# A change to a kernel

A Trainium2 kernel in raw Bass. Each change is traced through the code before it is run; then its result is given, and at the end why.

## The kernel

This version passes the check below. Parts that the changes do not touch are left out, as marked.

~~~python
from contextlib import ExitStack
import numpy as np
import concourse.bass as bass
from concourse import mybir
F32 = mybir.dt.float32
BF16 = mybir.dt.bfloat16
F32R = mybir.dt.float32r
U32 = mybir.dt.uint32
ALU = mybir.AluOpType
ACT = mybir.ActivationFunctionType
AX = mybir.AxisListType
P = 128
B = 32
D = 192
NPATCH, NTXT = 196, 77
S = 1 + NPATCH + NTXT
# ... lines 17 to 29 left out
NX = 4
N = B * S
CAP = N // NX
COLS = 2 * B + NG
FLAT = 3 * B
UNIT = 9
ROWS = 256
CT = (N + NX * (ROWS - 1)) // ROWS
UT = (N - CAP + NX * (ROWS - 1)) // ROWS
FIXED = -(-N // ROWS)
DEPTH = 4
TILES = -(-(CT + UT) // DEPTH) * DEPTH
# ... lines 42 to 53 left out
CONSTS = dict(valid=COLS, ids=COLS, away=COLS, seg=NX * COLS, seg9=NX * UNIT, seg96=NX * FLAT, quarter=4, rank=NX, base=2 * NX,
              kth=KTH, tile=TILES, rows=TILES, lane=1, one=2 * NX)
CWIDTH = sum(CONSTS.values())
# ... lines 57 to 70 left out
        for use, lag in uses:
# ... lines 72 to 74 left out
GEN, RND = ordinals(STEADY), ordinals(ROUNDS)
RORDER = list(RND)
class Turn:
    def __init__(self, t):
        self.t = t
        self.new, self.pre, self.mid, self.at, self.fin, self.end = (item(k, t) for k in range(6))
        self.tail = {k: item(str(k), t) for k in (0, 1, 7, 8, 9, 10, 11, 12)}
class Routed:
    def __init__(self, sb):
        self.consts = sb("route_consts", [P, CWIDTH])
        self.c, at = {}, 0
        for name, n in CONSTS.items():
            self.c[name] = self.consts[:, at:at + n]
            at += n
        self.before = sb("before", [P, P])
        self.ones = sb("ones", [P, P])
        self.ident = sb("ident", [P, P])
        self.by_token = sb("by_token", [P, COLS, NE])
        self.OH = sb("OH", [P, 2, NX, COLS])
        self.key = sb("key", [P, NX, COLS])
        self.pmax = sb("pmax", [P, COLS, 2])
        self.meta = sb("meta", [P, 2, COLS, 2])
        self.pos = sb("pos", [P, 2, COLS], U32)
        self.cnt = sb("cnt", [P, NX])
        self.counts = sb("counts", [P, 2 * NX])
        self.more = sb("more", [P, 2 * NX, KTH])
        self.nt = sb("nt", [P, 2 * NX])
        self.skip = sb("skip", [P, 2 * NX])
        self.first = sb("first", [P, 2 * NX])
        self.used = sb("used", [P, 2 * NX + 1])
        self.past = sb("past", [P, EARLY, NX - 1])
        self.tex = sb("tex", [P, EARLY])
        self.wrow = sb("wrow", [P, TILES], U32)
        self.lrow = sb("lrow", [P, TILES], U32)
        self.srow = sb("srow", [P, CT - FIXED], U32)
        self.stage = sb("stage", [P, 2, GROUP, RW])
        self.pad = sb("pad", [P, RW])
        self.padpos = sb("padpos", [P, 2, NX], U32)
class Handed:
    def __init__(self, sem):
        self.sorted_out = [sem(f"sorted_out{i}") for i in range(2)]
        self.pads_out = sem("pads_out")
        self.staged, self.ready = [sem(f"staged{i}") for i in range(2)], sem("stage_ready")
        self.pos_ready = sem("pos_ready")
        self.left = sem("left")
# ... lines 120 to 124 left out
def place_tiles(dve, K, done, ne, lo, hi, past, moved, tex, start):
# ... lines 126 to 130 left out
    done(dve.tensor_tensor(past, tile, each(K.first[:, 0:nj]), ALU.is_ge))
    done(dve.tensor_reduce(tex, past, AX.X, ALU.add))
    done(dve.tensor_scalar(K.wrow[:, lo:hi], tex, float(P), C["lane"], ALU.mult, ALU.add))
    done(dve.tensor_tensor(moved, past, each(K.skip[:, 0:nj]), ALU.mult))
    done(dve.tensor_reduce(tex, moved, AX.X, ALU.add))
    if start:
        done(dve.scalar_tensor_tensor(tex, bc(K.used[:, 0:1], [P, m]), float(ROWS), tex, ALU.mult, ALU.add))
# ... lines 138 to 144 left out
def staged_by(n):
    return sum(16 * (GROUP if m % GROUP < GROUP - 1 else GROUP + 3) for m in range(n % 2, n + 1, 2))
# ... lines 147 to 174 left out
def attention(nc, block, sem, H, A, K, rows_d, sorted_d, list_d, out):
    ctx = ExitStack()
    with ctx:
        def sb(name, shape, dt=F32):
            return ctx.enter_context(nc.sbuf_tensor(name, shape, dt))
# ... lines 180 to 248 left out
        x_in = sems("x_in", 2)
# ... lines 250 to 272 left out
        first = ((w_emb, "w_emb"), (base, "base"), (biasb, "biasb"), (ident, "ident"))
        loads = ((w_qkv, "w_qkv"), (cosw, "cosw"), (sinw, "sinw"), (masks, "masks"), (tmask_f, "tmask"), (w_o, "w_o"), (w_r, "w_r"),
                 (K.consts, "rconsts"), (K.before, "before"))
# ... lines 276 to 292 left out
        def _(sp):
            def load_x(b):
                sp.dma_start(xT[b % 2][:], A["xT"][b]).then_inc(x_in[b % 2], 16)
# ... lines 296 to 300 left out
            for t in map(Turn, range(TURNS)):
# ... lines 302 to 311 left out
                if t.t == 0:
                    load_x(0)
                    for dst, src in first:
# ... lines 315 to 383 left out
        def _(pe):
            pe.wait_ge(first_in, 16 * len(first))
# ... lines 386 to 393 left out
            def fill_round(use, i):
                if RND[use, i]:
                    last, b = RORDER[RND[use, i] - 1]
                    if last[0] == "S":
                        pe.wait_ge(exps, JG * b + int(last[1]) + 1)
                    else:
                        pe.wait_ge(r_emptied, 4 * b + 1 + ("M0", "M1", "M2", "T").index(last))
            def embed(b, k):
                if k == 0:
                    pe.wait_ge(x_in[b % 2], 16 * (b // 2 + 1))
# ... lines 404 to 485 left out
            def rank(u):
# ... lines 487 to 489 left out
                pe.matmul(g[:, 0:n], K.before[:], mine, start=True, stop=True)
# ... lines 491 to 689 left out
        def _(pool):
# ... lines 691 to 721 left out
            def send(t, k):
                n = staging(t)
                if n is not None:
                    send_staged(pool, K, H, sorted_d, n, k)
            for t in map(Turn, range(TURNS)):
# ... lines 727 to 738 left out
                send(t.t, 0)
                if t.at is not None:
                    causal(t.at, 0)
                send(t.t, 1)
# ... lines 743 to 748 left out
                send(t.t, 2)
# ... lines 750 to 775 left out
        def _(dve):
# ... lines 777 to 786 left out
            dve.wait_ge(first_in, 16 * len(first))
# ... lines 788 to 795 left out
            def done(ins):
                nonlocal made
                made += 1
                ins.then_inc(steps, 1)
                return made
# ... lines 801 to 904 left out
            def pads():
                for half in range(2):
                    dve.tensor_scalar(K.padpos[:, half, :], K.cnt[:], float(half * P), C["lane"], ALU.add, ALU.add).then_inc(pos_ready, 1)
            def early_tiles():
                then(dve.tensor_tensor(K.counts[:, 0:NX], K.cnt[:], C["base"][:, 0:NX], ALU.subtract))
                then(dve.tensor_scalar(K.counts[:, 0:NX], K.counts[:, 0:NX], float(1 - ROWS), None, ALU.add))
                count_tiles(dve, K, then, NX)
                dve.tensor_scalar(K.skip[:, 0:NX], K.nt[:, 0:NX], -float(ROWS), float(RN), ALU.mult, ALU.add)
                dve.memset(K.used[:], 0.0)
                then(dve.tensor_tensor_scan(K.first[:, 0:NX], C["one"][:, 0:NX], K.nt[:, 0:NX], 0.0, ALU.mult, ALU.add))
                place_tiles(dve, K, then, NX, 0, EARLY, K.past[:], K.past[:], K.tex[:], 0)
                then(dve.tensor_scalar(K.first[:, 0:NX], K.first[:, 0:NX], float(EARLY), None, ALU.min))
                dve.tensor_copy(K.used[:, 0:1], K.first[:, 0:1])
                then(dve.tensor_tensor(K.used[:, 1:NX], K.first[:, 1:NX], K.first[:, 0:NX - 1], ALU.subtract))
            for t in map(Turn, range(TURNS)):
# ... lines 920 to 1008 left out
                    g = take("RTt", t.tail[10])
                    emptied("RTt", t.tail[10], dve.tensor_copy(by_token[:, UNIT * t.tail[10] + UNIT - 1, :], g[:, 0:NE]))
                if t.tail[7] is not None:
                    if t.tail[7]:
                        dve.wait_ge(g_filled[bank("ATt", t.tail[7] - 1)], nth("ATt", t.tail[7] - 1))
                    divide("UTt", t.tail[7], 2, attt[:])
                if t.end is not None:
                    g = take("RT", t.end)
                    c = UNIT * (t.end // 4) + 2 * (t.end % 4)
                    emptied("RT", t.end, dve.tensor_copy(by_token[:, c:c + 2, :].rearrange("p c e -> p (c e)"), g[:, 0:2 * NE]))
                if t.tail[10] is not None:
                    dve.wait_ge(g_emptied[bank("RTt", t.tail[10])], nth("RTt", t.tail[10]))
                    soften(t.tail[10])
                if t.tail[11] is not None:
                    choose(t.tail[11])
                if t.tail[12] is not None:
                    position(t.tail[12])
                if t.tail[12] == NG - 1:
                    pads()
                if t.t == 4 * (NG - 2) + 13:
                    early_tiles()
                if t.tail[0] is not None:
                    g = t.tail[0]
                    if g:
                        dve.wait_ge(rrt_ready, g)
                    rotate("QKt", g, 2, ropeAt[:], ropeBt[:])
                g = (t.t + 1) // 4
                if t.t % 4 == 3 and g < NG:
# ... lines 1037 to 1048 stand in the diff
        return Tile(self.quad + (self.i + 1) // DEPTH, (self.i + 1) % DEPTH)
    def at_least(self, n):
        return self.number is None or self.number >= n
    def sorted(self):
        return self.number is not None and self.number < FIXED
    def both(self):
        return self.number is not None and FIXED <= self.number < CT
    def gathers(self):
        return (self.quad - len(range(self.i, FIXED, DEPTH))) * 32 + 32
    def lists(self):
        return (self.quad - len(range(self.i, FIXED, DEPTH))) * 16 + 16
# ... lines 1060 to 1085 stand in the diff
        def sb(name, shape, dt=F32):
            return ctx.enter_context(nc.sbuf_tensor(name, shape, dt))
        def ps(name):
            return ctx.enter_context(nc.psum_tensor(name, [P, 512], F32))
        def sems(name, n=DEPTH):
            return [sem(f"{name}{i}") for i in range(n)]
        C, eye, OH, key = K.c, K.ident, K.OH, K.key
        T = sb("T", [P, NX])
        cand = sb("cand", [P, NX])
        step = sb("step", [P, 1])
        gain = sb("gain", [P, NX])
        part = sb("part", [P, NX])
        need = sb("need", [P, NX])
        flag = sb("flag", [P, NX, COLS])
        tie = sb("tie", [P, NX, COLS])
        tie96 = sb("tie96", [P, NX, FLAT])
        run96 = sb("run96", [P, NX, FLAT])
        rk96 = sb("rk96", [P, NX, FLAT])
        mine96 = sb("mine96", [P, NX, NG, 4])
        run_ = sb("run", [P, NX, COLS])
        rk = sb("rk", [P, NX, COLS])
        posf = sb("posf", [P, COLS])
        drop = sb("drop", [P, COLS])
        wrow, lrow, counts, first = K.wrow, K.lrow, K.counts, K.first
        past = sb("late_past", [P, TILES - EARLY, 2 * NX - 1])
# ... lines 1111 to 1117 stand in the diff
        turns = sb("turns", [1, CT + 1 - FIXED], U32)
        warm = sb("warm", [P, 1])
        L = sb("L", [P, TILES * 4])
        gid = [sb(f"gid{i}", [P, 2], U32) for i in range(2)]
        sid = [sb(f"sid{i}", [P, 2], U32) for i in range(DEPTH)]
        W = [sb(f"W{i}", [P, WCOLS]) for i in range(DEPTH)]
        X = [sb(f"X{i}", [P, 2, RW]) for i in range(DEPTH)]
        base = [sb(f"base_rows{i}", [P, 2, D]) for i in range(DEPTH)]
        XH = [sb(f"XH{i}", [P, 2 * ROWS], F32R) for i in range(2)]
        XL = [sb(f"XL{i}", [P, ROWS], F32R) for i in range(2)]
        Wh = [sb(f"Wh{i}", [P, 2 * FF], F32R) for i in range(2)]
        Wl = [sb(f"Wl{i}", [P, 2 * FF], F32R) for i in range(2)]
        Gl = [sb(f"Gl{i}", [P, FC, ROWS]) for i in range(2)]
        Yb = sb("Yb", [P, 2, D])
        Y = [sb(f"Y{i}", [P, 2, D]) for i in range(DEPTH)]
        xt_ps, in_col, of_col = (ps(f"{x}_ps") for x in ("xt", "in_col", "of_col"))
        y_ps = [ps(f"y_ps{i}") for i in range(2)]
        h_ps = [ps(f"h_ps{i}") for i in range(3)]
        cnt_ps = in_col[:, 448:448 + NX]
        v = sem("v_steps")
        part_ready, counted = sem("part_ready"), sem("counted")
        ranks_in, ranks_out = sem("ranks_in"), sem("ranks_out")
        placed, ranked = sem("placed"), sem("ranked")
        cleared = sem("cleared")
        sorted_out, spread_out, merged = H.sorted_out, sem("spread_out"), sem("merged")
        list_in = sems("list_in")
        w_in, w2_in = sems("w_in"), sems("w2_in")
        gid_ready, sid_ready = sem("gid_ready"), sem("sid_ready")
        x_in, sorted_in = sems("rows_in"), sems("sorted_in")
        base_in = sems("base_in")
        xt_filled, xh_ready, xt_ready = sem("xt_filled"), sem("xh_ready"), sem("xt_ready")
        wh_ready, wl_ready = sem("wh_ready"), sem("wl_ready")
        h_filled, g_ready = sem("h_filled"), sem("g_ready")
        y_filled, yb_ready, y_ready = sem("y_filled"), sem("yb_ready"), sem("y_ready")
        y_out = sems("y_out")
        apart = {e: sem(f"apart_{i}") for i, e in enumerate((nc.sync.engine, nc.gpsimd.engine))}
        def wait_apart(eng, semaphore, value):
            eng.wait_ge(semaphore, value)
            if not isinstance(value, int):
                eng.sem_inc(apart[eng.engine], 1)
        out_rows = out.rearrange("b s d -> (b s) d")
        all_rows = rows_d.rearrange("b s d -> (b s) d")
# ... lines 1160 to 1170 stand in the diff
        def _(sp):
            def load_w(t):
                row = sp.value_load(wrow[0:1, bass.ds(t.n, 1)], min_val=0, max_val=(2 * NX - 1) * P)
                sp.dma_start(W[t.i][:, 0:W2O], A["experts"][bass.ds(row, P), 0:W2O]).then_inc(w_in[t.i], 16)
                if t.sorted() or t.both():
                    load_sorted(t)
                sp.dma_start(W[t.i][:, W2O:WCOLS], A["experts"][bass.ds(row, P), W2O:WCOLS]).then_inc(w2_in[t.i], 16)
            def load_sorted(t):
                if t.number == 0:
                    for half in range(2):
                        sp.wait_ge(sorted_out[half], 16 * GROUP * len(range(half, GROUP * (NG - 1), 2)))
                if t.number >= DEPTH:
                    sp.wait_ge(sid_ready, t.n - (DEPTH - 1))
                if t.both():
                    row = sp.value_load(K.srow[0:1, t.n - FIXED:t.n - FIXED + 1], min_val=0, max_val=NX * RN)
                else:
                    row = sp.value_load(lrow[0:1, bass.ds(t.n, 1)], min_val=0, max_val=NX * RN - ROWS)
                sp.dma_start(X[t.i][:], sorted_d[bass.ds(row, ROWS), :].rearrange("(p k) c -> p k c", k=2)).then_inc(sorted_in[t.i], 16)
            def load_list(t):
                if t.at_least(FIXED + DEPTH):
                    wait_apart(sp, list_in[t.i], t.lists() - 16)
                row = sp.value_load(lrow[0:1, bass.ds(t.n, 1)], min_val=0, max_val=NX * RN)
                sp.dma_start(L[:, bass.ds(t.n * 4, 4)], list_d[bass.ds(row, ROWS), :].rearrange("(p k) c -> p (k c)", k=2)).then_inc(list_in[t.i], 16)
            def body(t):
                if t.number == 0:
                    for i in range(DEPTH):
                        load_w(Tile(0, i))
                    for n in (UNITS, UNITS + 1):
                        load_stage(sp, K, H, rows_d, n)
                if t.number == 1:
                    load_stage(sp, K, H, rows_d, UNITS + 2)
                if t.at_least(DEPTH):
                    if t.number == EARLY:
                        sp.wait_ge(placed, 1)
                        for half in range(2):
                            sp.wait_ge(sorted_out[half], 16 * GROUP * len(range(half, GROUP * NG, 2)))
                        sp.wait_ge(H.pads_out, 16 * 2 * NX)
                    if t.number == FIXED:
                        sp.wait_ge(spread_out, 16 * COLS)
                    if not t.sorted():
                        load_list(t)
                    wait_apart(sp, y_ready, t.n - (DEPTH - 1))
                    load_w(t)
            tiles(sp, body, load_last, lambda t: None)
        @block.gpsimd
        def _(pool):
            for n in (UNITS, UNITS + 1):
                prepare(pool, K, H, n)
            for k in range(GROUP):
                send_staged(pool, K, H, sorted_d, UNITS, k)
            pool.sem_inc(gid_ready, FIXED)
            def list_ids(t):
                return L[:, bass.ds(t.n * 4, 4)].rearrange("p (k c) -> p k c", c=2)[:, :, 1]
            def list_scales(t):
# ... lines 1225 to 1232 stand in the diff
                    pick(t)
                wait_apart(pool, y_ready, t.n - (DEPTH - 1))
                if t.both():
                    pool.wait_ge(sorted_in[t.i], t.quad * 16 + 16)
                wait_apart(pool, gid_ready, t.n + 1)
                for k in range(2):
                    pool.indirect_dma_start(X[t.i][:, k, 0:RC], None, all_rows, bass.IndirectOffsetOnAxis(gid[t.par][:, k:k + 1], 0),
                                            bounds_check=N - 1, oob_is_err=False).then_inc(x_in[t.i], 16)
            def number(t):
                if t.at_least(DEPTH):
                    wait_apart(pool, y_out[t.i], t.quad * 32)
                if t.sorted() or t.both():
                    pool.wait_ge(sorted_in[t.i], t.quad * 16 + 16)
                ids = X[t.i][:, :, RC + 1] if t.sorted() or t.both() else list_ids(t)
                if t.both():
                    pool.tensor_tensor(X[t.i][:, :, RC], X[t.i][:, :, RC], list_scales(t), ALU.add).then_inc(merged, 1)
                    pool.tensor_tensor(X[t.i][:, :, RC + 1], X[t.i][:, :, RC + 1], list_ids(t), ALU.add).then_inc(merged, 1)
                    pool.wait_ge(merged, 3 * (t.number - FIXED) + 2)
                    pool.tensor_scalar(X[t.i][:, :, RC + 1], X[t.i][:, :, RC + 1], -NOWHERE, None, ALU.add).then_inc(merged, 1)
                    pool.wait_ge(merged, 3 * (t.number - FIXED) + 3)
                pool.tensor_copy(sid[t.i][:], ids).then_inc(sid_ready, 1)
            def fetch(t):
                if t.number is not None and t.number <= CT:
                    if t.number == FIXED:
                        pool.wait_ge(placed, 1)
                        pool.wait_ge(cleared, DEPTH)
                    turned = pool.value_load(turns[0:1, t.number - FIXED:t.number - FIXED + 1], min_val=0, max_val=32)
                    for n in range(t.number - DEPTH, t.number):
                        wait_apart(pool, y_out[n % DEPTH], turned + n // DEPTH * 32)
                number(t)
                wait_apart(pool, sid_ready, t.n + 1)
                for k in range(2):
                    pool.indirect_dma_start(base[t.i][:, k, :], None, out_rows, bass.IndirectOffsetOnAxis(sid[t.i][:, k:k + 1], 0),
                                            bounds_check=N - 1, oob_is_err=False).then_inc(base_in[t.i], 16)
            def send(t):
                wait_apart(pool, y_ready, t.n + 1)
                if not t.based():
                    wait_apart(pool, sid_ready, t.n + 1)
                for k in range(2):
                    pool.indirect_dma_start(out_rows, bass.IndirectOffsetOnAxis(sid[t.i][:, k:k + 1], 0), Y[t.i][:, k, :],
                                            None, bounds_check=N - 1, oob_is_err=False).then_inc(y_out[t.i], 16)
            def body(t):
                if t.number == 1:
                    for k in range(GROUP):
                        send_staged(pool, K, H, sorted_d, UNITS + 1, k)
                if t.number == 2:
                    prepare(pool, K, H, UNITS + 2)
                if t.number == 3:
                    for k in range(GROUP):
                        send_staged(pool, K, H, sorted_d, UNITS + 2, k)
                if t.number is not None and DEPTH <= t.number < DEPTH + NX:
                    if t.number == DEPTH:
                        pool.wait_ge(H.pos_ready, NG + 2)
                    for half in range(2):
                        send_pad(pool, K, sorted_d, half, t.number - DEPTH, H.pads_out)
                if t.number == DEPTH:
                    for x in base:
                        pool.memset(x[:], 0.0).then_inc(cleared, 1)
# ... lines 1291 to 1298 stand in the diff
                        fetch(t.before(2))
                if t.number is not None and t.number < STATIC - 1:
                    if t.number >= FIXED - 1:
                        pick(t.next())
                    if 2 <= t.n < FIXED + 2:
                        number(t.before(2))
                if t.number is not None and SPREAD <= t.number < FIXED - 3:
                    if t.number == SPREAD:
# ... lines 1307 to 1322 stand in the diff
                if t.sorted():
                    pe.wait_ge(sorted_in[t.i], t.quad * 16 + 16)
                else:
                    pe.wait_ge(x_in[t.i], t.gathers())
                if t.at_least(1):
                    pe.wait_ge(xt_ready, t.n)
                for k in range(2):
                    pe.transpose(xt_ps[:, k * P:(k + 1) * P], X[t.i][:, k, 0:P], eye[:])
                    mm = pe.transpose(xt_ps[:, ROWS + k * P:ROWS + (k + 1) * P],
                                      X[t.i][:, k, P:DX], eye[:])
                mm.then_inc(xt_filled, 1)
            def up(t):
                for f in range(FC):
                    if f == 0 or f == FC // 2:
                        pe.wait_ge(wl_ready, t.n * 2 + 1 + f // (FC // 2))
                    if f == 0:
                        pe.wait_ge(xt_ready, t.n + 1)
                    if not (t.number == 0 and f < 3):
                        pe.wait_ge(g_ready, t.n * FC + (f - 2))
                    a, b = slice(f * P, (f + 1) * P), slice(FF + f * P, FF + (f + 1) * P)
                    xa, xl, xb = XH[t.par][:, 0:ROWS], XL[t.par][:], XH[t.par][:, ROWS:2 * ROWS]
                    products = ((Wh, a, xa), (Wh, a, xl), (Wl, a, xa), (Wh, b, xb), (Wl, b, xb))
                    for k, (w, cols, x) in enumerate(products):
                        mm = pe.matmul(h_ps[f % 3][:, 0:ROWS], w[t.par][:, cols], x, start=(k == 0), stop=(k == len(products) - 1))
                    mm.then_inc(h_filled, 1)
            def down(t, k):
                if k == 0:
                    pe.wait_ge(g_ready, t.n * FC + FC)
                    pe.wait_ge(w2_in[t.i], t.quad * 16 + 16)
                    if t.at_least(2):
                        pe.wait_ge(yb_ready, t.n - 1)
                for f in range(FC):
                    mm = pe.matmul(y_ps[t.par][:, k * D:(k + 1) * D], Gl[t.par][:, f, k * P:(k + 1) * P],
                                   W[t.i][:, W2O + f * D:W2O + (f + 1) * D], start=(f == 0), stop=(f == FC - 1))
                if k == 1:
                    mm.then_inc(y_filled, 1)
            def ranks(k, src, n):
                pe.wait_ge(ranks_in, k + 1)
                pe.matmul(in_col[:, 0:n], K.before[:], src, start=True, stop=True)
                pe.matmul(of_col[:, 0:n], K.ones[:], src, start=True, stop=True).then_inc(ranks_out, 1)
            def count(n):
                pe.wait_ge(part_ready, n + 1)
                pe.matmul(cnt_ps, K.ones[:], part[:], start=True, stop=True).then_inc(counted, 1)
            def body(t):
# ... lines 1367 to 1382 stand in the diff
                if not t.opens:
                    down(t.before(1), 0)
                if searching:
                    count(LEAD + TESTS * t.n + 1)
                if not t.opens:
# ... lines 1388 to 1393 stand in the diff
            for k in range(LEAD):
                count(k)
            tiles(pe, body, load_last, finish)
        @block.scalar
        def _(act):
            act = nc.scalar
            act.wait_ge(H.left, 1)
            act.activation(warm[:], eye[:, 0:1], ACT.Gelu)
            def split(t, half):
                if t.at_least(2):
                    act.wait_ge(h_filled, (t.n - 1) * FC)
                act.wait_ge(w_in[t.i], t.quad * 16 + 16)
                act.activation(halves(Wh[t.par], half), halves(W[t.i], half), ACT.Copy).then_inc(wh_ready, 1)
            def turned(t):
                act.wait_ge(xt_filled, t.n + 1)
                if t.at_least(2):
                    act.wait_ge(h_filled, (t.n - 1) * FC)
                act.activation(XH[t.par][:], xt_ps[:], ACT.Copy).then_inc(xh_ready, 1)
            def body(t):
                if t.opens:
                    split(t, 0)
                    split(t, 1)
                    turned(t)
                if t.at_least(2):
                    act.wait_ge(y_filled, t.n - 1)
                for f in range(FC):
                    act.wait_ge(h_filled, t.n * FC + f + 1)
                    act.activation(Gl[t.par][:, f, :], h_ps[f % 3][:, 0:ROWS], ACT.Gelu,
                                   bias=W[t.i][:, B1O + f:B1O + f + 1]).then_inc(g_ready, 1)
                    if not t.closes and f == 2:
                        split(t.next(), 0)
                if not t.closes:
                    turned(t.next())
                    split(t.next(), 1)
            tiles(act, body, load_last, lambda t: None)
        @block.vector
        def _(dve):
            made = 0
            def done(ins):
                nonlocal made
                made += 1
                ins.then_inc(v, 1)
                dve.wait_ge(v, made)
# ... lines 1437 to 1441 left out
            def table(ne, lo, hi):
                count_tiles(dve, K, done, ne)
                done(dve.tensor_tensor(K.skip[:, 0:ne], K.nt[:, 0:ne], K.used[:, 1:ne + 1], ALU.subtract))
                dve.tensor_scalar(K.skip[:, 0:ne], K.skip[:, 0:ne], -float(ROWS), float(RN), ALU.mult, ALU.add)
                done(dve.tensor_tensor(K.nt[:, 0:ne], K.nt[:, 0:ne], K.used[:, 0:ne], ALU.subtract))
                done(dve.tensor_tensor_scan(first[:, 0:ne], C["one"][:, 0:ne], K.nt[:, 0:ne], 0.0, ALU.mult, ALU.add))
# ... lines 1448 to 1468 left out
            def split(t, half):
                dve.wait_ge(wh_ready, t.n * 2 + (half + 1))
                if t.at_least(2):
# ... lines 1472 to 1474 left out
            def finish_tile(t):
                if t.at_least(1):
                    dve.wait_ge(y_ready, t.n)
                dve.wait_ge(y_filled, t.n + 1)
                b2 = W[t.i][:, B2O:B2O + D].rearrange("p (a d) -> p a d", a=1).broadcast_to([P, 2, D])
                dve.tensor_tensor(Yb[:], y_ps[t.par][:, 0:2 * D].rearrange("p (t d) -> p t d", d=D), b2, ALU.add).then_inc(yb_ready, 1)
                if t.at_least(DEPTH):
                    dve.wait_ge(y_out[t.i], t.quad * 32)
                if t.based():
                    dve.wait_ge(base_in[t.i], t.bases())
                dve.wait_ge(yb_ready, t.n + 1)
                for k in range(2):
                    rest = base[t.i][:, k, :] if t.based() else X[t.i][:, k, DX:RC]
                    by = X[t.i][:, k, RC:RC + 1] if t.sorted() or t.both() else L[:, bass.ds(t.n * 4 + 2 * k, 1)]
                    ins = dve.scalar_tensor_tensor(Y[t.i][:, k, :], Yb[:, k, :], by, rest, ALU.mult, ALU.add)
                ins.then_inc(y_ready, 1)
            def test():
                done(dve.tensor_scalar(cand[:], T[:], step[:, 0:1], None, ALU.add))
                done(dve.tensor_tensor(flag[:], key[:], by_e(cand[:]), ALU.is_ge))
                dve.tensor_reduce(part[:], flag[:], AX.X, ALU.add).then_inc(part_ready, 1)
            def take(k):
                dve.wait_ge(counted, k + 1)
                done(dve.tensor_scalar(gain[:], cnt_ps, float(CAP), step[:, 0:1], ALU.is_ge, ALU.mult))
                dve.tensor_scalar(step[:], step[:], 0.5, None, ALU.mult)
                done(dve.tensor_tensor(T[:], T[:], gain[:], ALU.add))
            def ties():
                done(dve.tensor_tensor(flag[:], key[:], by_e(T[:]), ALU.is_gt))
                dve.tensor_reduce(part[:], flag[:], AX.X, ALU.add).then_inc(part_ready, 1)
                done(dve.tensor_tensor(tie[:], key[:], by_e(T[:]), ALU.is_equal))
                done(dve.tensor_tensor(tie[:], tie[:], OH[:, 0], ALU.mult))
                dve.tensor_copy(full96(tie96[:]), full(tie[:]))
                done(dve.tensor_tensor(tails96(tie96[:]), tail(tie[:]), quarter, ALU.mult))
                dve.sem_inc(ranks_in, 1)
            def drops():
                dve.wait_ge(counted, LEAD + TESTS * SEARCH + 1)
                done(dve.tensor_scalar(need[:], cnt_ps, -1.0, float(CAP), ALU.mult, ALU.add))
                dve.wait_ge(ranks_out, 1)
                n = NX * FLAT
                done(dve.tensor_tensor_scan(flat(run96[:]), C["seg96"], of_col[:, 0:n], 0.0, ALU.mult, ALU.add))
                done(dve.tensor_tensor(flat(rk96[:]), flat(run96[:]), of_col[:, 0:n], ALU.subtract))
                done(dve.tensor_tensor(flat(rk96[:]), flat(rk96[:]), in_col[:, 0:n], ALU.add))
                dve.tensor_copy(full(rk[:]), full96(rk96[:]))
                m = mine96[:].rearrange("p e g q -> p (e g) q")
                done(dve.tensor_tensor(m, tails96(rk96[:]), quarter, ALU.mult))
                done(dve.tensor_reduce(whole(rk[:])[:, :, 8], m, AX.X, ALU.add))
                done(dve.tensor_tensor(rk[:], rk[:], by_e(need[:]), ALU.is_ge))
                done(dve.tensor_tensor(rk[:], rk[:], tie[:], ALU.mult))
                done(dve.tensor_tensor(flag[:], key[:], by_e(T[:]), ALU.is_lt))
                done(dve.tensor_tensor(flag[:], flag[:], OH[:, 0], ALU.mult))
                done(dve.tensor_tensor(flag[:], flag[:], rk[:], ALU.add))
                done(dve.tensor_reduce(drop[:], over_e(flag[:]), AX.X, ALU.add))
                done(dve.tensor_tensor(OH[:, 1], OH[:, 1], by_c(drop[:]), ALU.mult))
                dve.sem_inc(ranks_in, 1)
            def unique_rows():
                dve.wait_ge(ranks_out, 2)
                n = NX * COLS
                done(dve.tensor_tensor_scan(flat(run_[:]), C["seg"], of_col[:, 0:n], 0.0, ALU.mult, ALU.add))
                done(dve.tensor_tensor(flat(rk[:]), flat(run_[:]), of_col[:, 0:n], ALU.subtract))
                done(dve.tensor_tensor(flat(rk[:]), flat(rk[:]), in_col[:, 0:n], ALU.add))
                done(dve.tensor_tensor(rk[:], rk[:], by_e(C["base"][:, NX:2 * NX]), ALU.add))
                done(dve.tensor_tensor(rk[:], rk[:], OH[:, 1], ALU.mult))
                done(dve.tensor_reduce(posf[:], over_e(rk[:]), AX.X, ALU.add))
                done(dve.tensor_scalar(drop[:], drop[:], -AWAY, AWAY, ALU.mult, ALU.add))
                done(dve.tensor_tensor(K.pos[:, 1, :], posf[:], drop[:], ALU.add))
                dve.sem_inc(ranked, 1)
            def unique_tiles():
                done(dve.tensor_tensor(counts[:, 0:NX], K.cnt[:], C["base"][:, 0:NX], ALU.subtract))
                done(dve.tensor_copy(counts[:, NX:2 * NX], run_[:, :, COLS - 1]))
                table(2 * NX, EARLY, TILES)
                done(dve.tensor_tensor(rowf[:], tex[:, FIXED - EARLY:TILES - EARLY], C["rows"][:, FIXED - EARLY:TILES - EARLY], ALU.add))
                done(dve.tensor_scalar(lrow[:, FIXED:TILES], rowf[:], float(ROWS - NX * RN), 0.0, ALU.add, ALU.max))
                done(dve.tensor_scalar(K.srow[:], rowf[:, 0:CT - FIXED], float(NX * RN), None, ALU.min))
                done(dve.tensor_tensor(turns_f[:], C["tile"][0:1, FIXED - EARLY:CT + 1 - EARLY],
                                       first[0:1, NX - 1:NX].broadcast_to([1, CT + 1 - FIXED]), ALU.is_equal))
                done(dve.tensor_scalar(turns[:], turns_f[:], 32.0, None, ALU.mult))
                quads = C["tile"][0:1, 0:TILES:DEPTH]
                done(dve.tensor_scalar(first[0:1, 2 * NX - 1:2 * NX], first[0:1, 2 * NX - 1:2 * NX], float(EARLY), None, ALU.add))
# ... lines 1552 to 1558 stand in the diff
                if t.opens:
# ... lines 1560 to 1567 stand in the diff
                    test()
                if not t.closes:
                    split(t.next(), 0)
                if searching:
                    take(LEAD + TESTS * t.n)
                    test()
                if not t.closes:
                    turned(t.next())
                if searching:
                    take(LEAD + TESTS * t.n + 1)
                    test()
                if not t.closes:
                    split(t.next(), 1)
                if not t.opens:
                    finish_tile(t.before(1))
                if t.number == TIES:
                    ties()
                if t.number == DROPS:
                    drops()
                if t.number == PLACE:
                    unique_rows()
                if t.number == PLACE + 1:
                    unique_tiles()
            for k in range(LEAD):
                test()
                take(k)
            tiles(dve, body, load_last, finish_tile)
def build(nc, A, out):
    ctx = ExitStack()
    with ctx:
        K = Routed(lambda name, shape, dt=F32: ctx.enter_context(nc.sbuf_tensor(name, shape, dt)))
        sem = lambda name: ctx.enter_context(nc.semaphore(name))
# ... lines 1600 to 1607 left out
IN_NAMES = ["xT", "txt", "ident", "masks", "tmask", "cosw", "sinw", "base", "biasb", "w_emb", "w_qkv", "w_o", "w_r", "rconsts", "before", "experts"]
def layout(I):
# ... lines 1610 to 1644 left out
    c = dict(valid=valid, ids=np.where(valid, ids, 0), away=np.where(valid, 0.0, AWAY), seg=np.tile(col > 0, (P, NX)),
             seg9=np.tile(np.arange(UNIT) > 0, (P, NX)), seg96=np.tile(np.arange(FLAT) > 0, (P, NX)),
             quarter=lane // SLOT == np.arange(4)[None, :], rank=np.tile(NX - np.arange(NX), (P, 1)),
             base=np.tile(np.concatenate([RN * np.arange(NX), ROWS + RN * np.arange(NX)]), (P, 1)), kth=np.tile(ROWS * np.arange(KTH), (P, 1)),
             tile=np.tile(np.arange(TILES), (P, 1)), rows=np.tile(ROWS * np.arange(TILES), (P, 1)), lane=lane, one=np.ones((P, 2 * NX)))
    o["rconsts"] = np.concatenate([c[k].astype(np.float32) for k in CONSTS], 1)
    o["before"] = (lane < np.arange(P)[None, :]).astype(np.float32)
# ... lines 1652 to 1673 left out
~~~

## The check

Each version is built for the chip and then run in the instruction-level simulator with its race detector on. The run must end, and the outputs must be finite and agree with the reference within bounds. A version can fail by a data race, a semaphore race, a deadlock, NaN or inf, wrong values, a read of memory that it has not written, or a refusal by the build. The simulator fills memory that was never written with NaN and refuses most reads of bytes that still belong to an earlier tile. The race detector takes semaphore waits and drains, with what follows from them, as order. Queue order serves between TensorE's matmuls and transposes, except in the row-tile case below; on another engine it does not order a compute instruction's write after an earlier compute instruction's read, whatever the distance. It also counts as data races, when nothing orders them, two engines on one PSUM bank and 32-partition quadrant, reads included; two matmuls from different row tiles of one tiling mode into one bank and quadrant; and two Pool instructions in which different Q7 cores both read or both write the same 16 partitions, the cores being counted from each operand's start partition. A wait on an engine's compute instruction covers its earlier compute instructions. Most reads of SBUF or PSUM bytes last written under another tensor's name are refused, padding included.

## Change 1, to the kernel above

~~~diff
--- before.py
+++ after.py
@@ -1037,12 +1037,11 @@
                     aggr(LN1T, 1, norm_tail(g))
                     scale_tail(g)
 class Tile:
-    def __init__(self, quad, i, since=None):
-        self.since = since
+    def __init__(self, quad, i):
         self.quad, self.i, self.n, self.par = quad, i, quad * DEPTH + i, i % 2
         self.number = self.n if isinstance(quad, int) else None
-        self.opens = self.number == 0 or self.number is None and i == 0
-        self.closes = i == DEPTH - 1 and (self.number is None or self.number == STATIC - 1)
+        self.opens = self.number is None or self.number == 0
+        self.closes = self.number is None or self.number == STATIC - 1
     def before(self, k):
         return Tile(self.quad, self.i - k) if self.i >= k else Tile(self.quad - 1, self.i - k + DEPTH)
     def next(self):
@@ -1060,26 +1059,26 @@
     def based(self):
         return self.at_least(FIXED)
     def bases(self):
-        since = self.quad - len(range(self.i, FIXED, DEPTH)) if self.since is None else self.since
-        return since * 32 + 32
+        return (self.quad - len(range(self.i, FIXED, DEPTH))) * 32 + 32
 UNITS = GROUP * (NG - 1)
 STATIC = (-(-CT // DEPTH) + 1) * DEPTH
 LEAD, SEARCH, TESTS = 4, 8, 3
-TIES, DROPS, PLACE = SEARCH, SEARCH + 1, SEARCH + 2
+TIES, DROPS, PLACE = SEARCH, SEARCH + 1, SEARCH + 3
 SPREAD = PLACE + 1
-BEFORE = [sum(4 if n < SPREAD + 9 else 3 for n in range(SPREAD, t)) for t in range(FIXED - 2)]
+BEFORE = [sum(4 if n < SPREAD + 12 else 3 for n in range(SPREAD, t)) for t in range(FIXED - 2)]
 assert LEAD + SEARCH * TESTS >= 27 and BEFORE[-1] >= COLS
 def tiles(eng, body, load_last, finish):
     for n in range(STATIC):
         body(Tile(n // DEPTH, n % DEPTH))
-    last, since = load_last(eng)
+    finish(Tile(STATIC // DEPTH - 1, DEPTH - 1))
+    last = load_last(eng)
     with eng.Fori(STATIC // DEPTH, TILES // DEPTH) as quad:
         with eng.If(quad < last + 1):
             for i in range(DEPTH):
                 body(Tile(quad, i))
+                finish(Tile(quad, i))
         with eng.Else():
             eng.nop()
-    finish(Tile(last, DEPTH - 1, since))
 def experts(nc, block, sem, H, A, K, rows_d, sorted_d, list_d, out):
     ctx = ExitStack()
     with ctx:
@@ -1111,7 +1110,7 @@
         moved = sb("late_moved", [P, TILES - EARLY, 2 * NX - 1])
         tex = sb("late_tex", [P, TILES - EARLY])
         rowf = sb("rowf", [P, TILES - FIXED])
-        last_quad = sb("last_quad", [1, 2], U32)
+        last_quad = sb("last_quad", [1, 1], U32)
         end_f = sb("end_f", [1, 1])
         quads_f = sb("quads_f", [1, TILES // DEPTH])
         turns_f = sb("turns_f", [1, CT + 1 - FIXED])
@@ -1160,11 +1159,7 @@
         def load_last(eng):
             if eng is not nc.vector:
                 eng.wait_ge(placed, 1)
-            last = eng.value_load(last_quad[0:1, 0:1], min_val=STATIC // DEPTH - 1, max_val=TILES // DEPTH - 1)
-            if eng is not nc.vector:
-                return last, None
-            first = len(range(DEPTH - 1, FIXED, DEPTH))
-            return last, eng.value_load(last_quad[0:1, 1:2], min_val=STATIC // DEPTH - 1 - first, max_val=TILES // DEPTH - 1 - first)
+            return eng.value_load(last_quad[0:1, 0:1], min_val=STATIC // DEPTH - 1, max_val=TILES // DEPTH - 1)
         def halves(w, half):
             return w[:, 0:2 * FF].rearrange("p (c h f) -> p c h f", c=2, h=2)[:, :, half, :]
         @block.sync
@@ -1225,8 +1220,8 @@
                 return L[:, bass.ds(t.n * 4, 4)].rearrange("p (k c) -> p k c", c=2)[:, :, 0]
             def pick(t):
                 wait_apart(pool, list_in[t.i], t.lists())
-                if t.at_least(FIXED + 2):
-                    wait_apart(pool, x_in[(t.i - 2) % DEPTH], t.before(2).gathers())
+                if t.number is not None and t.number >= FIXED + 2:
+                    pool.wait_ge(x_in[(t.i - 2) % DEPTH], t.before(2).gathers())
                 pool.tensor_copy(gid[t.par][:], list_ids(t)).then_inc(gid_ready, 1)
             def gather(t):
                 if t.number is None:
@@ -1291,8 +1286,7 @@
                 if not t.sorted():
                     gather(t)
                 if t.number is None:
-                    fetch(t.before(1))
-                    send(t.before(2))
+                    fetch(t)
                 elif t.n >= 3:
                     send(t.before(3))
                     if t.n >= FIXED + 2:
@@ -1307,16 +1301,18 @@
                         pool.wait_ge(ranked, 1)
                     for c in range(min(BEFORE[t.number], COLS), min(BEFORE[t.number + 1], COLS)):
                         send_ids(pool, K, list_d, 1, c, spread_out)
-                if t.number == STATIC - 1:
+            def finish(t):
+                if t.number is not None:
                     send(t.before(2))
                     fetch(t.before(1))
-            def finish(t):
-                fetch(t)
-                send(t.before(1))
+                    fetch(t)
+                    send(t.before(1))
                 send(t)
-                for e in y_out:
-                    wait_apart(pool, e, t.quad * 32 + 32)
+                if t.number is None:
+                    wait_apart(pool, y_out[t.i], t.quad * 32 + 32)
             tiles(pool, body, load_last, finish)
+            for e in y_out:
+                pool.wait_ge(e, STATIC // DEPTH * 32)
         @block.tensor
         def _(pe):
             def turn(t):
@@ -1367,16 +1363,10 @@
                 searching = t.number is not None and t.number < SEARCH
                 if t.opens:
                     turn(t)
-                    if t.number is None:
-                        down(t.before(1), 0)
-                        down(t.before(1), 1)
                 up(t)
                 if searching:
                     count(LEAD + TESTS * t.n)
-                if t.number == DROPS:
-                    count(LEAD + TESTS * SEARCH)
-                    ranks(0, tie96[:].rearrange("p e c -> p (e c)"), NX * FLAT)
-                if t.number == DROPS + 1:
+                if t.number == PLACE:
                     ranks(1, OH[:, 1].rearrange("p e c -> p (e c)"), NX * COLS)
                 if not t.closes:
                     turn(t.next())
@@ -1388,6 +1378,9 @@
                     down(t.before(1), 1)
                 if searching:
                     count(LEAD + TESTS * t.n + 2)
+                if t.number == DROPS:
+                    count(LEAD + TESTS * SEARCH)
+                    ranks(0, tie96[:].rearrange("p e c -> p (e c)"), NX * FLAT)
             def finish(t):
                 down(t, 0)
                 down(t, 1)
@@ -1552,7 +1545,6 @@
                 done(dve.tensor_tensor(quads_f[:], quads, first[0:1, 2 * NX - 1:2 * NX].broadcast_to([1, TILES // DEPTH]), ALU.is_lt))
                 done(dve.tensor_reduce(end_f[:], quads_f[:], AX.X, ALU.add))
                 done(dve.tensor_scalar(last_quad[:, 0:1], end_f[:], float(STATIC // DEPTH), -1.0, ALU.max, ALU.add))
-                done(dve.tensor_scalar(last_quad[:, 1:2], end_f[:], float(STATIC // DEPTH), -1.0 - len(range(DEPTH - 1, FIXED, DEPTH)), ALU.max, ALU.add))
                 dve.sem_inc(placed, 1)
             def body(t):
                 searching = t.number is not None and t.number < SEARCH
@@ -1560,8 +1552,6 @@
                     split(t, 0)
                     split(t, 1)
                     turned(t)
-                    if t.number is None:
-                        finish_tile(t.before(1))
                 if t.number is not None and 0 < t.number <= SEARCH:
                     take(LEAD + TESTS * t.n - 1)
                 if searching:
~~~

### Trace

1. The diff, hunk by hunk.
- `Tile.__init__`: drops `since`; every loop tile now opens and closes.
- `bases`: `base_in` target from `quad` and the slot `i`, without `since`.
- `PLACE` 10 to 11, `SPREAD` 11 to 12, `BEFORE` has 12 columns of four: timing of `ranked`, `placed`, `spread_out`.
- `tiles`: `finish` after the last static tile and after every loop tile.
- `last_quad` becomes [1, 1]; `load_last` loads one value; the second write goes.
- `pick`: the `x_in` wait guarding `gid` stays for static tiles only.
- Pool body and `finish`: new order of `fetch` and `send`; `y_out` waits.
- PE: loop-time `down` removed; `ranks(1)` at `PLACE`; `count` and `ranks(0)` at the end of body `DROPS`; `cnt_ps`, `in_col`, `of_col`.
- DVE: loop-time `finish_tile(t.before(1))` removed from the body.

2. Constants. S = 274, N = 8768, CAP = 2192, FIXED = 35, CT = 9788 // 256 = 38, UT = 7596 // 256 = 29, TILES = 68, STATIC = (10 + 1) * 4 = 44. FLAT = 96 = UNIT * NG + 4 * NG - NG gives NG = 8, so COLS = 72. The loop runs quad 11 to 16, tiles 44 to 67. SEARCH = TIES = 8, DROPS = 9, PLACE = 11. The definition of EARLY is left out.

3. Does the assert hold? `BEFORE[-1]` is t = 32: n = 12 to 31, twelve fours and eight threes, 48 + 24 = 72 >= 72. Bodies 12 to 31 send columns 0 to 71, so `spread_out` reaches 16 * 72. 4 + 24 = 28 >= 27. The build accepts this.

4. Does the later placement stall the early tiles? `placed` rises in DVE body 12. SP waits for it at tile EARLY, and DVE body 12 needs `split(t.next())` of tile 13, so EARLY must exceed 13. `early_tiles` plans tiles for tokens sorted during attention and `past` is sized `TILES - EARLY` with `FIXED - EARLY >= 0`; the value itself is not printed. `ranked` rises in DVE body 11, which finishes tile 10. Pool body 12 first runs `send(9)` (`y_ready` 10), then waits for `ranked`; DVE's `finish_tile(10)` wants `y_out` of tile 6, sent in pool body 9. No cycle forms there.

5. The moved PE work. End of PE body 9: `count(28)` waits `part_ready` 29, `ranks(0)` waits `ranks_in` 1; both come from `ties()` in DVE body 8, which needs no PE work later than `down(7)`. DVE body 9 runs `finish_tile(8)` (PE body 9, before the count), then `drops()` waits `counted` 29 and `ranks_out` 1. PE body 11 `ranks(1)` waits `ranks_in` 2 from `drops()`, and DVE body 11 waits `ranks_out` 2. `up(11)` needs DVE body 10, already behind `drops()`. The order is acyclic.

6. Is there a bank conflict on `in_col`? `cnt_ps` is `in_col[:, 448:452]`; `ranks(0)` writes columns 0 to 383 of the same bank. In `drops`:
`dve.wait_ge(counted, LEAD + TESTS * SEARCH + 1)`, then `tensor_scalar(need[:], cnt_ps, ...)`, then `dve.wait_ge(ranks_out, 1)`.
PE issues `count(28)`, raising `counted` to 29, then `pe.matmul(in_col[:, 0:n], K.before[:], ...)`. That matmul waits only `ranks_in` 1, raised in `ties()`, before the read of `cnt_ps`. The Trainium skill, "PSUM — Partial Sum Buffer", states that two engines on one bank and quadrant collide even at different columns. So the read needs an order against the `ranks(0)` write.

7. What ordered the pair before? Formerly both PE calls stood after `up(9)` and ahead of `down(8, 0)` and `down(8, 1)`. DVE body 9 runs `finish_tile(8)` with `dve.wait_ge(y_filled, 9)` before `drops()`. `y_filled` 9 comes from the last matmul of `down(8, 1)`, and a wait on an engine's compute instruction covers its earlier compute instructions, so `ranks(0)` was complete before `need` read `cnt_ps`.

8. What orders it now? Both calls follow `down(8, 1)`, so `y_filled` 9 no longer covers them. The DVE's latest PE wait before the read is `counted` 29, which covers `count(28)` but not the later `ranks(0)` matmul. In the other direction, PE waits on nothing the DVE raises after the read: `ranks_in` 2 comes at the end of `drops`, and `ranks(0)` asks for 1. `done` only waits on the DVE's own `v`. The DVE read of `in_col` columns 448 to 451 and the PE write of columns 0 to 383, all four quadrants, are unordered on every schedule: a data race in static tile 9.

9. `count(28)` against `take(27)`. `take(27)` reads `cnt_ps` at the start of DVE body 8 under `done`; `part_ready` 29 follows it. That write is ordered. `ranks(1)` against the reads in `drops` is closed by `ranks_in` 2.

10. The static tail on pool. Body 43 sends 40, fetches 41; `finish` sends 41, fetches 42 and 43, sends 42 and 43. DVE `finish_tile(42)` in body 43 waits `base_in` from `fetch(42)`, which needs `y_ready` 42 (DVE body 42) and `y_out` of tile 38. `finish_tile(43)` needs `fetch(43)`, issued before `send(42)`. Each tile is fetched and sent once; `y_out[i]` ends at 11 * 32 = 352, the final wait.

11. Loop tiles. Tile 44: SP waits `y_ready` 41; pool gathers, fetches (`y_out[0]` 352), sends after `y_ready` 45, waits `y_out[0]` 384. PE `turn`, `up`, `down`; `yb_ready` 43 is met. ACT `split` waits `h_filled` 43 * FC. `bases()` for slot 0: 9 fixed tiles, (11 - 9) * 32 + 32 = 96, from tiles 36, 40, 44. Tile 67, slot 3: (16 - 8) * 32 + 32 = 288, nine tiles 35 to 67. The counts agree.

12. The dropped `x_in` wait. `pick(44)` rewrites `gid[0]`, read by the gathers of tile 42. Pool has passed `send(43)` with `y_ready` 44, behind `y_filled`, `down(42)`, `turn(42)` and its `x_in` wait. Later tiles chain likewise through `send(t - 1)`. This is ordered. `last_quad[0:1, 0:1]` is still written before `placed`.

13. Weighing. The build checks pass and no wait cycle appears in the printed lines; EARLY against 13 stays unseen and would matter only at tile 12 or 13, after tile 9. The bank conflict of step 8 is certain on every schedule and is met first. The forecast is a data race between the `cnt_ps` read in `drops` and the first matmul of `ranks(0)`.

Verdict before the run: it fails with a data race (chance of passing: 4 in 100).

### Result

The version failed with a data race.

~~~text
PsumBankConflict: PSUM bank conflict (core 0): DVE READ(in_col_ps) and the earlier PE WRITE(in_col_ps) both use PSUM bank 1, partitions 0-31, and nothing orders them: the earlier instruction is PE instruction #6154 and engine DVE is only synchronized with PE instructions through #6153.
Prior Instruction I-17936 :  PE Matmult wait:S[ranks_in]>=1 out=[dt.float32@in_col_ps_set:[[512, 128], [1, 384]]] in=[dt.float32@tie96_set:[[384, 128], [1, 384]], dt.float32@before_set:[[128, 128], [1, 128]]] start_tensor_calc=True stop_tensor_calc=True tile_size=(128, 128) tile_position=(0, 0) 
Current Instruction I-21992 : DVE TensorScalarPtr wait:S[counted]>=29 out=[dt.float32@need_set:[[4, 128], [1, 4]]] in=[dt.float32@in_col_ps_set+448:[[512, 128], [1, 4]], -1, 2192] op0=AluOpType.mult reverse0=False op1=AluOpType.add reverse1=False apply_transpose=False is_tensor_scalar_addr=False is_scalar_tensor_tensor=False is_tensor_tensor_scan=False negate_second_output=False  update:S[v_steps]++1
~~~

## Trying a fix

Step 8 found this: PE #6154 is the first `ranks(0)` matmul, writing 384 columns of `in_col`, while `counted` 29 covers PE only through #6153. The `need` read at column 448 requires `ranks_out` 1, so `drops` must take that wait before reading.

~~~diff
--- before.py
+++ after.py
@@ -1501,6 +1501,6 @@
             def drops():
                 dve.wait_ge(counted, LEAD + TESTS * SEARCH + 1)
+                dve.wait_ge(ranks_out, 1)
                 done(dve.tensor_scalar(need[:], cnt_ps, -1.0, float(CAP), ALU.mult, ALU.add))
-                dve.wait_ge(ranks_out, 1)
                 n = NX * FLAT
                 done(dve.tensor_tensor_scan(flat(run96[:]), C["seg96"], of_col[:, 0:n], 0.0, ALU.mult, ALU.add))
~~~

`ranks_out` 1 covers both `ranks(0)` matmuls before `need` reads `cnt_ps`. No cycle arises, since `ranks(0)` needs only `ranks_in` 1 from `ties`. Its columns 0 to 383 leave the counts at 448 to 451 intact, and `ranks(1)` still waits for `ranks_in` 2. No count or space changes. The remaining risk is a fault in the reordered pool tail or loop, which this stop hid, or an unseen value of EARLY. Chance of passing: 84 in 100.

The patched version passed the check.

The run confirms that the `ranks_out` wait orders the `need` read, and it shows no second fault in the reordered tail or the loop quads that ran; the patched version was not run on a chip. The patch cures the fault. It gives up only the overlap of `need` with `ranks(0)`. Calling `ranks(0)` before `count(28)` on PE is another place, since `counted` 29 would then cover both; no run tested that.

## Why change 1 failed

The rule that decides the case is in the Trainium skill, "PSUM — Partial Sum Buffer": two engines must not use one bank and quadrant at once, even at disjoint columns.

Before the change, `down(8, 1)` followed both calls, and the `y_filled` wait in `finish_tile(8)` covered them before `drops()` began.

A chip would be harmed too where the two accesses overlap: that page gives a `PSUM_COLLISION` error and mostly wrong read data (not run on a chip).

The trace in hindsight. Step 8 decided it, and steps 6 and 7 supplied the shared bank and the lost cover. Step 2 inferred NG = 8 from the printed FLAT and UNIT, and step 4 rested on EARLY, whose definition is left out. The pass of the patched version, which differs from the failing one only in `drops()`, settles for the simulator that EARLY causes no stall and that the static tail of step 10 holds. It settles the loop counts and the dropped `x_in` wait of steps 11 and 12 only for the loop quads that its inputs ran, a number that is not printed.

To carry over. When matmuls are moved in the PE stream, list every read and write by another engine in their PSUM bank and quadrants, slices at other columns included. Check that waits, with what follows from them, still order each one either after the moved write or before it. A wait placed for another purpose may have been the only cover.
